# A change to a kernel

A Trainium2 kernel in raw Bass. Each change is traced through the code before it is run; then its result is given, and at the end why.

## The inputs

From the reference program:

~~~python
kernel_name = 'mk_decoder_postln_d1_seqx_r8_f8d048'
~~~

The reference program's inputs, by name, type and shape:

~~~text
x: float32 [32, 56, 128]
ctx_1024: float32 [32, 1500, 128]
L0_attn_Wq: float32 [128, 128]
L0_attn_Wk: float32 [128, 128]
L0_attn_Wv: float32 [128, 128]
L0_attn_Wo: float32 [128, 128]
L0_attn_Ww1: float32 [128, 8]
L0_attn_Ww2: float32 [8, 128]
L0_attn_Wb: float32 [128, 16]
L0_attn_Wf: float32 [128, 16]
L0_attn_delta: float32 [16]
L0_xattn_Wq: float32 [128, 128]
L0_xattn_bq: float32 [128]
L0_xattn_Wk: float32 [128, 128]
L0_xattn_bk: float32 [128]
L0_xattn_Wv: float32 [128, 128]
L0_xattn_bv: float32 [128]
L0_ffn_ln1_g: float32 [128]
L0_ffn_ln1_b: float32 [128]
L0_ffn_w_qkv: float32 [128, 384]
L0_ffn_b_qkv: float32 [384]
L0_ffn_w_o: float32 [128, 128]
L0_ffn_b_o: float32 [128]
L0_ffn_ln2_g: float32 [128]
L0_ffn_ln2_b: float32 [128]
L0_ffn_gate_w: float32 [128, 8]
L0_ffn_gate_b: float32 [8]
L0_ffn_W1: float32 [8, 128, 512]
L0_ffn_b1: float32 [8, 512]
L0_ffn_W2: float32 [8, 512, 128]
L0_ffn_b2: float32 [8, 128]
~~~

## The kernel

This version passes the check below. Parts that the changes do not touch are left out, as marked.

~~~python
from contextlib import ExitStack
import concourse.bass as bass
from concourse import mybir
F32 = mybir.dt.float32
F32R = mybir.dt.float32r
I32 = mybir.dt.int32
ALU = mybir.AluOpType
ACT = mybir.ActivationFunctionType
AX = mybir.AxisListType
NB, NS, D, H = 32, 56, 128, 16
HD = D // H
NT = NB // 2
TP = 2 * NS
NTOK = NB * NS
CH = 4
CW = NTOK // CH
T8 = 8
NK = NS // T8
GB = NB // CH
HB = NB // 2
NCTX = 1500
NCC = 12
CR = NCTX // NCC
QP = 120
NE, FF = 8, 4 * D
FC = FF // 128
NEG = -1.0e30
EPS = 1e-05
UPPER = -(1 << 12)
SCALE_HD = float(HD) ** -0.5
SCALE_D = float(D) ** -0.5
def live(j, n):
    return not isinstance(j, int) or 0 <= j < n
def past(j, r):
    return not isinstance(j, int) or j >= r
def at(i, n):
    return isinstance(i, int) and i == n
def pipeline(eng, n, skew, lo, unroll, body):
    for i in range(lo):
        body(i, i % unroll)
    with eng.Fori(lo // unroll, n // unroll, 1) as r:
        for u in range(unroll):
            body(r * unroll + u, u)
    for i in range(n, n + skew):
        body(i, i % unroll)
def build(nc, a, out):
    ctx = ExitStack()
    with ctx:
        def sb(name, shape, dtype=F32):
            return ctx.enter_context(nc.sbuf_tensor(name, shape, dtype))
        def sem(name):
            return ctx.enter_context(nc.semaphore(name))
        ps = ctx.enter_context(nc.psum_tensor("ps", [128, 8, 512], F32))
        ident = sb("ident", [128, 128])
        blockones = sb("blockones", [128, 128])
        head_win = sb("head_win", [128, 15 * H])
        fc_win = sb("fc_win", [128, 15 * H])
        fc_neg = sb("fc_neg", [128, T8 * H])
        causal8 = sb("causal8", [128, T8])
        half_mask = sb("half_mask", [TP, 2 * HD])
        quad_mask = sb("quad_mask", [128, 4])
        ones_row = sb("ones_row", [1, TP])
        wq = sb("wq", [D, D]); wk = sb("wk", [D, D]); wv = sb("wv", [D, D]); wo = sb("wo", [D, D])
# ... lines 64 to 74 left out
        BVR, BOR, GBR = rows_b[:, 0:D], rows_b[:, D:2 * D], rows_b[:, 2 * D:]
# ... lines 76 to 78 left out
        with nc.sbuf_tensor("early", [128, 2 * NTOK], F32) as early:
            pass
        xh = sb("xh", [D, NTOK], F32R); xl = sb("xl", [D, NTOK], F32R)
        with nc.sbuf_tensor("xT", [D, 4 * FF], F32) as xT:
# ... lines 83 to 92 left out
        class Region:
            def __init__(self, name, size):
                self.t, self.size = sb(name, [128, size]), size
                self.at = 0
            def take(self, n):
                self.at += n
                assert self.at <= self.size, (self.at, self.size)
                return self.t[:, self.at - n:self.at]
            def restart(self, at=0):
                self.at = at
        R1 = Region("R1", 7 * NTOK + 2 * NTOK)
        R2 = Region("R2", NK * NB * NS)
        qT, kT, wT, bwT, fcT, tmpA, tmpB = (R1.take(NTOK) for _ in range(7))
        halves = R1.at
        Tw = R1.take(2 * HB * NS).rearrange("p (h n) -> p h n", h=2)
        Xw = R1.take(2 * HB * NS).rearrange("p (h n) -> p h n", h=2)
        Tq = early[:, :].rearrange("p (h r n) -> p h r n", h=2, r=2)
        E = R2.take(NK * NB * NS).rearrange("p (k n) -> p k n", k=NK)
# ... lines 111 to 116 left out
        ctxr = R1.take(4 * 2 * NCC * D).rearrange("p (r b n) -> p r b n", r=4, b=2)
        ctx_end = R1.at
        cT = R2.take(2 * 2 * NCTX).rearrange("p (r n) -> p r n", r=2)
        px = R2.take(2 * NCTX).rearrange("p (r n) -> p r n", r=2)
# ... lines 121 to 129 left out
        pfT = R1.take(2 * 8 * QP).rearrange("p (r n) -> p r n", r=2)
        vpf = R1.take(4 * 2 * 384).rearrange("p (r b n) -> p r b n", r=4, b=2)
        ofT = R1.take(2 * TP).rearrange("p (r n) -> p r n", r=2)
        h2s = R1.take(4 * TP).rearrange("p (r n) -> p r n", r=4)
# ... lines 134 to 153 left out
        b_ct = sem("b_ct"); b_cta = sem("b_cta"); b_ctd = sem("b_ctd"); b_sc = sem("b_sc"); b_mx = sem("b_mx"); b_m2 = sem("b_m2")
        b_nb = sem("b_nb"); b_exp = sem("b_exp"); b_ptr = sem("b_ptr"); b_pta = sem("b_pta"); b_ptd = sem("b_ptd"); b_pv = sem("b_pv")
        b_rd = sem("b_rd"); b_on = sem("b_on"); b_ont = sem("b_ont"); b_one = sem("b_one"); b_wv = sem("b_wv"); b_y = sem("b_y")
        b_st = sem("b_st"); b_mv = sem("b_mv"); b_ln = sem("b_ln"); b_rs = sem("b_rs"); b_x2 = sem("b_x2"); b_st2 = sem("b_st2")
        b_mv2 = sem("b_mv2"); b_ln2 = sem("b_ln2"); b_rs2 = sem("b_rs2"); b_h = sem("b_h"); b_ht = sem("b_ht"); b_hte = sem("b_hte")
        b_rb = sem("b_rb")
        c_zero = sem("c_zero"); c_hs = sem("c_hs"); c_qkv = sem("c_qkv"); c_q = sem("c_q"); c_km = sem("c_km"); c_vp = sem("c_vp")
        c_sc = sem("c_sc"); c_mx = sem("c_mx"); c_sub = sem("c_sub"); c_exp = sem("c_exp"); c_sum = sem("c_sum"); c_ri = sem("c_ri")
        c_nrm = sem("c_nrm"); c_ptr = sem("c_ptr"); c_pte = sem("c_pte"); c_pv = sem("c_pv"); c_o = sem("c_o"); c_wo = sem("c_wo")
# ... lines 163 to 169 left out
        def tok(t):
            return t[:, 0:NTOK].rearrange("p (b n) -> p b n", n=NS)
        GATES_T, FCT_T = 3, 6
# ... lines 173 to 176 left out
        def _(sp):
# ... lines 178 to 183 left out
            X, F = "L0_xattn_", "L0_ffn_"
# ... lines 185 to 189 left out
            for t, v in ((BQ, a[X + "bq"]), (BK, a[X + "bk"]), (G1, a[F + "ln1_g"]), (B1, a[F + "ln1_b"]), (FQ, bqkv[0]),
                         (FK, bqkv[1]), (FV, bqkv[2]), (G2, a[F + "ln2_g"]), (B2, a[F + "ln2_b"])):
                sp.dma_start(t, v if len(v.shape) == 2 else v.rearrange("(d o) -> d o", o=1)).then_inc(s_w2, 16)
            for lo, v in ((0, a[X + "bv"]), (D, a[F + "b_o"]), (2 * D, a[F + "gate_b"])):
                sp.dma_start(rows[:, lo:lo + v.shape[0]], v.rearrange("(o d) -> o d", o=1)).then_inc(s_w2, 16)
            ctx_v = a["ctx_1024"].rearrange("(i two) (p c) d -> i p two (c d)", two=2, c=NCC)
            sp.wait_ge(s_S, 2 * NS)
            sp.wait_ge(s_K, 2 * (NS - 1))
            for i in range(4):
                sp.dma_start(ctxr[0:CR, i], ctx_v[i]).then_inc(b_ctx[i], 16)
            with sp.Fori(1, NT // 4, 1) as r:
                for u in range(4):
                    sp.wait_ge(b_pv, r * 4 + u - 3)
                    sp.wait_ge(s_S, 2 * NS)
                    sp.dma_start(ctxr[0:CR, u], ctx_v[r * 4 + u]).then_inc(b_ctx[u], 16)
            w1_v = a[F + "W1"]
            w2_v = a[F + "W2"].rearrange("e (c f) d -> e f c d", f=128)
            def expert(e, u):
                sp.dma_start(w1r[:, u, :], w1_v[e]).then_inc(m_w[u], 16)
                sp.dma_start(w2r[:, u], w2_v[e]).then_inc(m_w[u], 16)
            expert(0, 0)
            expert(1, 1)
            with sp.Fori(1, NE // 2, 1) as r:
                for u in range(2):
                    e = r * 2 + u
# ... lines 215 to 223 left out
        NW2 = 20 * 16
        def stat(u, lo, n=1, rows=TP):
            return small[0:rows, u % 4, lo:lo + n]
        ST1, MV1, LN1, RS1, ST2, MV2, LN2, RS2 = 0, 6, 8, 9, 10, 16, 18, 19
        MX, QB, M2, NBI, DEN, RDN, HMX, HSM, HRI = 20, 21, 22, 23, 24, 25, 26, 42, 58
        @block.gpsimd
        def _(pool):
            links = [0]
            def link(ins):
                links[0] += 1
                ins.then_inc(s_link, 1)
                pool.wait_ge(s_link, links[0])
# ... lines 236 to 274 left out
            K, Q = tok(kT), tok(qT)
            pool.wait_ge(s_wk, 8)
            pool.wait_ge(s_ev0, 20)
            for t in range(NS):
                W = T8 * (t // T8 + 1)
# ... lines 280 to 288 left out
            def rstd(var, eps_sum, out, mv, ln, rs, j):
                pool.wait_ge(mv, j + 1)
                nc.gpsimd.tensor_tensor(eps_sum, var, eps_ln[0:TP, :], ALU.add).then_inc(ln, 1)
                pool.wait_ge(ln, j + 1)
                nc.gpsimd.tensor_tensor(out, eps_sum, minus_half[0:TP, :], ALU.pow).then_inc(rs, 1)
# ... lines 294 to 299 left out
            def body_a(i, u):
# ... lines 301 to 313 left out
                if live(j, NT):
                    pool.wait_ge(a_x1, j + 1)
                    nc.gpsimd.tensor_tensor(res[:, bass.ds(j, 1), :].rearrange("p i d -> p (i d)"), stage[0:TP, (u - 3) % 4, 1, :], BVR,
                                            ALU.add).then_inc(a_rb, 1)
            pipeline(pool, NT, 3, 8, 4, body_a)
            def body_b(i, u):
                if live(i, NT):
                    pool.wait_ge(b_qxe, NT)
                    if past(i, 2):
                        pool.wait_ge(b_qt, i - 1)
                    nc.gpsimd.tensor_copy(qxs[:, u % 2, :], qx[:, bass.ts(i, TP)]).then_inc(b_qxs, 1)
                j, v = i - 5, u - 5
                if live(j, NT):
                    x2 = stage[0:TP, v % 4, 1, :]
                    rstd(stat(v, MV1 + 1), stat(v, LN1), stat(v, RS1), b_mv, b_ln, b_rs, j)
                    rstd(stat(v, MV2 + 1), stat(v, LN2), stat(v, RS2), b_mv2, b_ln2, b_rs2, j)
                    pool.wait_ge(b_x2, j + 1)
                    nc.gpsimd.tensor_tensor(res[:, bass.ds(j, 1), :].rearrange("p i d -> p (i d)"), x2, BOR, ALU.add).then_inc(b_rb, 1)
                    nc.gpsimd.tensor_copy(x2n[:, bass.ds(j, 1), :].rearrange("p i d -> p (i d)"), x2).then_inc(b_rb, 1)
            pipeline(pool, NT, 6, 8, 4, body_b)
            pool.wait_ge(b_pv, NT)
            pool.memset(vpf, 0.0).then_inc(c_zero, 1)
            def lower(e, u):
                pool.wait_ge(m_wm, e + 1)
                if past(e, 2):
                    pool.wait_ge(m_hid, CH * FC * (e - 1))
                else:
                    pool.wait_ge(c_hs, NT)
                nc.gpsimd.tensor_tensor(w1l[:, u, :], w1r[:, u, :], w1m[:, u, :], ALU.subtract).then_inc(m_wl, 1)
            def body_c(i, u):
                if live(i, NT):
                    pool.wait_ge(b_hte, NT)
                    if past(i, 4):
                        pool.wait_ge(c_qkv, i - 3)
                    nc.gpsimd.tensor_copy(hs[:, u % 4, :, :].rearrange("p b (r n) -> p b r n", r=2),
                                          xT[:, bass.ts(i, TP)].rearrange("p (b n) -> p b n", b=2).unsqueeze(2)
                                          .broadcast_to([128, 2, 2, NS])).then_inc(c_hs, 1)
                j = i - 5
                if live(j, NT):
                    rstd(stat(u - 5, MV1 + 1), stat(u - 5, LN1), stat(u - 5, RS1), c_mv, c_ln, c_rs, j)
                    pool.wait_ge(c_y, j + 1)
                    pool.wait_ge(b_rb, 2 * NT)
                    nc.gpsimd.tensor_tensor(acc[:, bass.ds(j, 1), :].rearrange("p i d -> p (i d)"), stage[0:TP, (u - 5) % 4, 0, :],
                                            x2n[:, bass.ds(j, 1), :].rearrange("p i d -> p (i d)"), ALU.add).then_inc(c_acc, 1)
                j = i - 2
                if live(j, NT):
                    pool.wait_ge(c_ri, j + 1)
                    p = pf[0:QP, u % 2, :].rearrange("p (h j) -> p h j", h=H)
                    nc.gpsimd.tensor_tensor(p, p, stat(u - 2, HRI, H, QP).unsqueeze(2).broadcast_to([QP, H, NS]),
                                            ALU.mult).then_inc(c_nrm, 1)
                j = i - 6
                if live(j, NT):
                    pool.wait_ge(c_xm, j + 1)
                    nc.gpsimd.tensor_tensor(xl[:, bass.ts(j, TP)], h2s[:, (u - 6) % 4, :], xm[:, u % 2, :],
                                            ALU.subtract).then_inc(c_xl, 1)
                if at(i, NT):
                    lower(0, 0)
                if at(i, NT + 2):
                    lower(1, 1)
            pipeline(pool, NT, 7, 8, 4, body_c)
            with pool.Fori(1, NE // 2, 1) as r:
                for u in range(2):
                    lower(r * 2 + u, u)
            for c in range(CH):
                four = slice(4 * c, 4 * c + 4)
                pool.wait_ge(f_mv, 4 * (c + 1))
                nc.gpsimd.tensor_tensor(gs[:, 1, four], gt[:, 1, four, 1], eps_ln[0:TP, :].broadcast_to([TP, 4]), ALU.add).then_inc(f_ln, 1)
                pool.wait_ge(f_ln, c + 1)
                nc.gpsimd.tensor_tensor(gs[:, 2, four], gs[:, 1, four], minus_half[0:TP, :].broadcast_to([TP, 4]), ALU.pow).then_inc(f_rs, 1)
        @block.scalar
        def _(act):
            def chunk(t, c):
                return t[:, c * CW:(c + 1) * CW]
            for c in range(CH):
                act.wait_ge(s_pe0, 1 + c)
                nc.scalar.copy(chunk(xT, c), ps[:, c, 0:CW]).then_inc(s_ev0, 1)
            for c in range(CH):
# ... lines 391 to 418 left out
            for k in range(NK - 1):
                W = T8 * (k + 1)
# ... lines 421 to 423 left out
            def last_exponentials(c):
                act.wait_ge(s_sub, NK + c)
                e = E[:, NK - 1, c * CW:(c + 1) * CW]
                nc.scalar.activation(e, e, ACT.Exp).then_inc(s_exp, 1)
# ... lines 428 to 437 left out
            def body_a(i, u):
                for c in range(1, CH):
                    if at(i, 3 * (c - 1)):
                        last_exponentials(c)
                if live(i, NT):
# ... lines 443 to 460 left out
                if live(j, NT):
                    act.wait_ge(a_xt, j + 1)
                    nc.scalar.copy(xT[:, bass.ts(j, TP)], ps[:, 7, 0:TP]).then_inc(a_xe, 1)
            pipeline(act, NT, 4, 8, 4, body_a)
            def body_b(i, u):
                if live(i, NT):
                    act.wait_ge(b_qt, i + 1)
# ... lines 468 to 470 left out
                for q in (0, 2, 4):
# ... lines 472 to 476 left out
                    j = i - 4
                    if q == 2 and live(j, NT):
                        act.wait_ge(b_ont, j + 1)
                        if past(j, 2):
# ... lines 481 to 484 left out
                if live(j, NT):
                    for r in range(2):
                        act.wait_ge(b_ptr, 3 * j + r + 1)
                        if r == 0 and past(j, 2):
                            act.wait_ge(b_pv, j - 1)
                        nc.scalar.copy(pxT[0:CR, u % 2, r * 4 * QP:(r + 1) * 4 * QP], ps[0:CR, 5, 0:4 * QP]).then_inc(b_pta, 1)
                j = i - 5
                if live(j, NT):
                    act.wait_ge(s_w2, NW2)
                    act.wait_ge(b_ht, j + 1)
                    nc.scalar.activation(xT[:, bass.ts(j, TP)], ps[:, 7, 384:384 + TP], ACT.Identity, bias=B1,
                                         scale=G1).then_inc(b_hte, 1)
                j = i - 1
                if live(j, NT):
                    act.wait_ge(b_nb, j + 1)
                    if past(j, 2):
                        act.wait_ge(b_ptr, 3 * (j - 1))
                    nc.scalar.activation(px[0:QP, (u - 1) % 2, :].rearrange("p (t n) -> p t n", t=3), ps[0:QP, 0:3, 0:4 * CR],
                                         ACT.Exp, bias=stat(u - 1, NBI, 1, QP), scale=SCALE_D,
                                         accum_out=stat(u - 1, DEN, 1, QP)).then_inc(b_exp, 1)
            pipeline(act, NT, 5, 8, 4, body_b)
            def upper_act(e, u):
                act.wait_ge(s_prep_ev, 4)
                if past(e, 2):
                    act.wait_ge(m_relu, CH * FC * (e - 1))
                nc.scalar.copy(b1e[:, u, :], b1T[:, bass.ds(e * FC, FC)]).then_inc(m_b1, 1)
                act.wait_ge(m_wm, e + 1)
                if past(e, 2):
                    act.wait_ge(m_hid, CH * FC * (e - 1))
                else:
                    act.wait_ge(c_hs, NT)
                nc.scalar.copy(w1h[:, u, :], w1m[:, u, :]).then_inc(m_wh, 1)
            def hidden_act(e, u, c):
                n = e * CH + c
                for f in range(FC):
                    if f == 0:
                        act.wait_ge(m_b1, e + 1)
                        if past(n, 2):
                            act.wait_ge(m_out, n - 1)
                    act.wait_ge(m_hid, n * FC + f + 1)
                    nc.scalar.activation(hid[:, c % 2, f, :], ps[:, 1 + f, 0:CW], ACT.Relu,
                                         bias=b1e[:, u, f:f + 1]).then_inc(m_relu, 1)
            def body_c(i, u):
                if live(i, NT):
                    act.wait_ge(c_qkv, i + 1)
                    if past(i, 2):
                        act.wait_ge(c_sc, i - 1)
                    nc.scalar.activation(qs[:, u % 2, :], ps[:, 0, 0:TP], ACT.Identity, bias=FQ).then_inc(c_q, 1)
                j = i - 5
                if live(j, NT):
                    act.wait_ge(c_ht, j + 1)
                    if past(j, 4):
                        act.wait_ge(c_gt, j - 3)
                        act.wait_ge(c_xl, j - 3)
                    nc.scalar.activation(h2s[:, (u - 5) % 4, :], ps[:, 0, 0:TP], ACT.Identity, bias=B2,
                                         scale=G2).then_inc(c_hte, 1)
                j = i - 2
                if live(j, NT):
                    act.wait_ge(c_ptr, j + 1)
                    if past(j, 2):
                        act.wait_ge(c_pv, j - 1)
                    nc.scalar.copy(pfT[0:TP, u % 2, :].rearrange("p (k n) -> p k n", k=2), ps[0:TP, 5:7, 0:4 * QP]).then_inc(c_pte, 1)
                j = i - 1
                if live(j, NT):
                    act.wait_ge(c_sub, j + 1)
                    p = pf[0:QP, (u - 1) % 2, :]
                    nc.scalar.activation(p, p, ACT.Exp, scale=SCALE_HD).then_inc(c_exp, 1)
                j = i - 3
                if live(j, NT):
                    act.wait_ge(c_pv, j + 1)
                    if past(j, 2):
                        act.wait_ge(c_wo, j - 1)
                    nc.scalar.activation(ofT[:, (u - 3) % 2, :], ps[:, 7, 0:TP], ACT.Identity, bias=FV).then_inc(c_o, 1)
                j = i - 6
                if live(j, NT):
                    act.wait_ge(c_xm, j + 1)
                    nc.scalar.copy(xh[:, bass.ts(j, TP)], xm[:, u % 2, :]).then_inc(c_xh, 1)
                if at(i, NT):
                    upper_act(0, 0)
                if at(i, NT + 2):
                    hidden_act(0, 0, 0)
                if at(i, NT + 4):
                    hidden_act(0, 0, 1)
            pipeline(act, NT, 6, 8, 4, body_c)
            hidden_act(0, 0, 2)
            act.wait_ge(m_link, 12)
            nc.scalar.activation(gs[:, 4, :], gs[:, 4, :], ACT.Exp).then_inc(m_e, 1)
            hidden_act(0, 0, 3)
            upper_act(1, 1)
            for c in range(CH):
                hidden_act(1, 1, c)
            with act.Fori(1, NE // 2, 1) as r:
                for u in range(2):
                    upper_act(r * 2 + u, u)
                    for c in range(CH):
                        hidden_act(r * 2 + u, u, c)
        @block.vector
        def _(dve):
            K, Wv, BW = tok(kT), tok(wT), tok(bwT)
            dve.wait_ge(s_w1, NW1)
            dve.tensor_copy(wb_rep[:, :].rearrange("p (h d) -> p h d", d=HD),
# ... lines 586 to 588 left out
            def cols_of(t, c):
                return t[:, c * CW:(c + 1) * CW]
# ... lines 591 to 602 left out
            def beta_w():
                dve.wait_ge(s_act0, 3)
                dve.scalar_tensor_tensor(bwT[:, :], bwT[:, :], 2.0, wT[:, :], ALU.mult, ALU.mult).then_inc(s_dve0, 1)
                dve.wait_ge(s_dve0, 2)
            def gates():
                dve.wait_ge(s_act0, 6)
                dve.scalar_tensor_tensor(tmpA[:, :], fcT[:, :], 0.0, tmpA[:, :], ALU.min, ALU.subtract).then_inc(s_dve0, 1)
                dve.wait_ge(s_dve0, 3)
                dve.wait_ge(s_first, 1)
                dve.tensor_tensor_scan(fcT[:, :], tmpB[:, :], tmpA[:, :], 0.0, ALU.mult, ALU.add).then_inc(s_dve0, 1)
            def gates_by_query():
                dve.wait_ge(s_fct, 1)
                dve.tensor_copy(fct8[:, :, :], ps[:, 0, FCT0:].rearrange("p (b k) -> p b k", k=NK)).then_inc(s_fct8, 1)
            def step_T(t, half):
                bs = slice(half * HB, (half + 1) * HB)
                if t >= 2:
                    dve.wait_ge(s_K, 2 * (t - 2) + half + 1)
                dve.tensor_tensor(Tw[:, half, 0:HB * t].rearrange("p (b j) -> p b j", j=t), K[:, bs, 0:t],
                                  Wv[:, bs, t:t + 1].broadcast_to([128, HB, t]), ALU.mult).then_inc(s_T, 1)
            def softmax_logits(k):
                W = T8 * (k + 1)
# ... lines 624 to 656 left out
            def softmax_sum(k):
                W = T8 * (k + 1)
                e = E[:, k, :].rearrange("p (b j) -> p b j", j=NS)
                dve.wait_ge(s_exp, k + 1)
                dve.tensor_reduce(rowsum[:, k, :], e[:, :, 0:W], AX.X, ALU.add).then_inc(s_sum, 1)
                dve.wait_ge(s_sum, k + 1)
                dve.reciprocal(rinv[:, k, :], rowsum[:, k, :]).then_inc(s_rinv, 1)
# ... lines 664 to 666 left out
            for t in range(1, NS):
# ... lines 668 to 685 left out
                if t % T8 == 0:
                    softmax_logits(t // T8 - 1)
                if t % T8 == 2 and t > T8:
                    softmax_sum(t // T8 - 1)
            softmax_logits(NK - 1)
# ... lines 691 to 694 left out
            def body_a(i, u):
                for c in range(1, CH):
                    if at(i, 3 * (c - 1) + 1):
                        last_part(c, 1)
                        if c < CH - 1:
# ... lines 700 to 719 left out
                if live(j, NT):
# ... lines 721 to 727 left out
                    dve.bn_aggr(stat(u - 2, MV1, 2), stat(u - 2, ST1, 6)).then_inc(a_mv, 1)
            pipeline(dve, NT, 3, 8, 4, body_a)
            def normalise(i, u):
                j = i - 3
                if live(j, NT):
                    dve.wait_ge(b_exp, j + 1)
                    dve.reciprocal(stat(u - 3, RDN, 1, QP), stat(u - 3, DEN, 1, QP)).then_inc(b_rd, 1)
                    dve.wait_ge(b_rd, j + 1)
                    dve.wait_ge(b_pv, j + 1)
                    if past(j, 2):
                        dve.wait_ge(b_ont, j - 1)
                    dve.tensor_scalar(onx[:, (u - 3) % 2, :], ps[0:QP, 6, 0:D], stat(u - 3, RDN, 1, QP), None,
                                      ALU.mult).then_inc(b_on, 1)
            def residual(i, u, y):
                j = i - 4
                if live(j, NT):
                    dve.wait_ge(b_wv, j + 1)
                    dve.tensor_tensor(y, ps[0:TP, 7, 256:384], res[:, bass.ds(j, 1), :].rearrange("p i d -> p (i d)"), ALU.add).then_inc(b_y, 1)
                    dve.wait_ge(b_y, j + 1)
                    dve.bn_stats(stat(u, ST1, 6), y).then_inc(b_st, 1)
                    dve.wait_ge(s_vev, 2)
                    dve.wait_ge(b_st, j + 1)
                    dve.bn_aggr(stat(u, MV1, 2), stat(u, ST1, 6)).then_inc(b_mv, 1)
            def body_b(i, u):
                y, x2, h = (stage[0:TP, u % 4, k, :] for k in range(3))
                if live(i, NT):
                    dve.wait_ge(b_qte, i + 1)
                    dve.tensor_copy(stat(u, QB, 1, QP), ps[0:QP, 7, TP:TP + 1]).then_inc(b_qb, 1)
                for q in (1, 3, 5):
                    if live(i, NT):
                        dve.wait_ge(b_ct, 6 * i + q + 1)
                        if q == 1 and past(i, 2):
                            dve.wait_ge(b_sc, i - 1)
                        b, t = q // 3, q % 3
# ... lines 762 to 767 left out
                if live(j, NT):
                    dve.wait_ge(b_sc, j + 1)
                    dve.tensor_reduce(stat(u - 1, MX, 1, QP), ps[0:QP, 0:3, 0:4 * CR], AX.XY, ALU.max).then_inc(b_mx, 1)
                    dve.wait_ge(b_mx, j + 1)
                    dve.tensor_scalar(stat(u - 1, M2, 1, QP), stat(u - 1, MX, 1, QP), stat(u - 1, QB, 1, QP), None,
                                      ALU.add).then_inc(b_m2, 1)
                    dve.wait_ge(b_m2, j + 1)
# ... lines 775 to 777 left out
                if live(j, NT):
                    dve.wait_ge(b_ptr, 3 * j + 3)
                    if past(j, 2):
                        dve.wait_ge(b_pv, j - 1)
                    dve.tensor_copy(pxT[0:CR, u % 2, 2 * 4 * QP:], ps[0:CR, 5, 0:4 * QP]).then_inc(b_ptd, 1)
                j = i - 4
                if live(j, NT):
                    dve.wait_ge(b_rs, j + 1)
                    if past(j, 4):
                        dve.wait_ge(b_rb, 2 * (j - 3))
                    dve.tensor_scalar(x2, y, stat(u, MV1), stat(u, RS1), ALU.subtract, ALU.mult).then_inc(b_x2, 1)
                    dve.wait_ge(b_x2, j + 1)
                    dve.bn_stats(stat(u, ST2, 6), x2).then_inc(b_st2, 1)
                    dve.wait_ge(s_vev, 2)
                    dve.wait_ge(b_st2, j + 1)
                    dve.bn_aggr(stat(u, MV2, 2), stat(u, ST2, 6)).then_inc(b_mv2, 1)
                    dve.wait_ge(b_rs2, j + 1)
                    if past(j, 4):
                        dve.wait_ge(b_ht, j - 3)
                    dve.tensor_scalar(h, x2, stat(u, MV2), stat(u, RS2), ALU.subtract, ALU.mult).then_inc(b_h, 1)
            pipeline(dve, NT, 5, 8, 4, body_b)
            def upper(e, u):
                dve.wait_ge(m_w[u], 16 * (e - u) + 32)
                if past(e, 2):
                    dve.wait_ge(m_wh, e - 1)
                    dve.wait_ge(m_wl, e - 1)
                dve.tensor_scalar(w1m[:, u, :].bitcast(I32), w1r[:, u, :].bitcast(I32), UPPER, None,
                                  ALU.bitwise_and).then_inc(m_wm, 1)
            dve.wait_ge(c_zero, 1)
            dve.wait_ge(b_rb, 2 * NT)
            def body_c(i, u):
                if live(i, NT):
                    dve.wait_ge(c_q, i + 1)
                    if past(i, 2):
                        dve.wait_ge(c_sc, i - 1)
                    dve.scalar_tensor_tensor(km[:, u % 2, :, :], ps[:, 0, TP:2 * TP].unsqueeze(1).broadcast_to([128, 4, TP]), FK,
                                             quad_mask[:, :].unsqueeze(2).broadcast_to([128, 4, TP]), ALU.add, ALU.mult)\
                        .then_inc(c_km, 1)
                    if past(i, 4):
                        dve.wait_ge(c_pv, i - 3)
                    dve.tensor_tensor(vpf[0:TP, u % 4, :, :].rearrange("p b (k c) -> p b k c", c=48)[:, :, :, 0:2 * HD],
                                      ps[0:TP, 0, 2 * TP:2 * TP + 2 * D].rearrange("p (b k c) -> p b k c", b=2, c=2 * HD),
                                      half_mask[:, :].unsqueeze(1).unsqueeze(1).broadcast_to([TP, 2, 8, 2 * HD]),
                                      ALU.mult).then_inc(c_vp, 1)
                j = i - 4
                y, h = stage[0:TP, u % 4, 0, :], stage[0:TP, u % 4, 2, :]
                if live(j, NT):
                    dve.wait_ge(c_wo, j + 1)
                    if past(j, 4):
                        dve.wait_ge(c_acc, j - 3)
                    dve.tensor_tensor(y, ps[0:TP, 7, 128:256], res[:, bass.ds(j, 1), :].rearrange("p i d -> p (i d)"), ALU.add).then_inc(c_y, 1)
                    dve.wait_ge(c_y, j + 1)
                    dve.bn_stats(stat(u, ST1, 6), y).then_inc(c_st, 1)
                    dve.wait_ge(s_vev, 2)
                    dve.wait_ge(c_st, j + 1)
                    dve.bn_aggr(stat(u, MV1, 2), stat(u, ST1, 6)).then_inc(c_mv, 1)
                j = i - 6
                if live(j, NT):
                    dve.wait_ge(c_hte, j + 1)
                    if past(j, 2):
                        dve.wait_ge(c_xl, j - 1)
                        dve.wait_ge(c_xh, j - 1)
                    dve.tensor_scalar(xm[:, u % 2, :].bitcast(I32), h2s[:, (u - 6) % 4, :].bitcast(I32), UPPER, None,
                                      ALU.bitwise_and).then_inc(c_xm, 1)
                j = i - 1
# ... lines 843 to 852 left out
                                      .broadcast_to([QP, 4, 4, NS]), ALU.subtract).then_inc(c_sub, 1)
                j = i - 4
                if live(j, NT):
                    dve.wait_ge(c_rs, j + 1)
                    if past(j, 4):
                        dve.wait_ge(c_ht, j - 3)
                    dve.tensor_scalar(h, y, stat(u, MV1), stat(u, RS1), ALU.subtract, ALU.mult).then_inc(c_h, 1)
                j = i - 6
                if live(j, NT):
                    dve.wait_ge(c_gt, j + 1)
                    dve.tensor_tensor(lg[:, bass.ds(j, 1), :].rearrange("p i d -> p (i d)"), ps[0:TP, 0, 480:480 + NE], GBR, ALU.add).then_inc(c_lg, 1)
                j = i - 1
                if live(j, NT):
                    dve.wait_ge(c_exp, j + 1)
                    dve.tensor_reduce(stat(u - 1, HSM, H, QP), p.rearrange("p (h j) -> p h j", j=NS), AX.X, ALU.add).then_inc(c_sum, 1)
                    dve.wait_ge(c_sum, j + 1)
                    dve.reciprocal(stat(u - 1, HRI, H, QP), stat(u - 1, HSM, H, QP)).then_inc(c_ri, 1)
            for i in range(8):
                body_c(i, i % 4)
            for e in range(2):
                upper(e, e)
            with dve.Fori(8 // 4, NT // 4, 1) as r:
                for u in range(4):
                    body_c(r * 4 + u, u)
            for i in range(NT, NT + 6):
                body_c(i, i % 4)
            links = [0]
            def link(ins):
                links[0] += 1
                ins.then_inc(m_link, 1)
                dve.wait_ge(m_link, links[0])
            dve.wait_ge(c_lg, NT)
            def wide(x):
                return x.unsqueeze(2).broadcast_to([TP, NT, NE])
            iota_w = iota8[:, :].unsqueeze(1).broadcast_to([TP, NT, NE])
            eq, val, one1, l2, one2 = (gt[:, k, :, :] for k in range(5))
            def largest(logits, top, one):
                link(dve.tensor_reduce(top, logits, AX.X, ALU.max))
                link(dve.tensor_tensor(eq, logits, wide(top), ALU.is_equal))
                link(dve.scalar_tensor_tensor(val, eq, -float(NE), iota_w, ALU.mult, ALU.add))
                link(dve.tensor_reduce(gs[:, 5, :], val, AX.X, ALU.min))
                link(dve.tensor_tensor(one, val, wide(gs[:, 5, :]), ALU.is_equal))
            largest(lg[:, :, :], gs[:, 0, :], one1)
# ... lines 896 to 898 left out
            dve.wait_ge(m_e, 1)
            link(dve.tensor_scalar(gs[:, 2, :], gs[:, 4, :], 1.0, None, ALU.add))
            link(dve.reciprocal(gs[:, 3, :], gs[:, 2, :]))
            link(dve.tensor_tensor(gs[:, 2, :], gs[:, 4, :], gs[:, 3, :], ALU.mult))
# ... lines 903 to 919 left out
            def weigh(e, c):
                n = e * CH + c
                dve.wait_ge(m_out, n + 1)
                if past(n, CH):
                    dve.wait_ge(m_acc, 4 * (n - 3))
                for k in range(4):
                    t = acc[:, 4 * c + k, :]
                    dve.scalar_tensor_tensor(t, ps[0:TP, 5 + c % 2, k * D:(k + 1) * D],
                                             ew[:, 4 * c + k, bass.ds(e, 1)], t, ALU.mult, ALU.add).then_inc(m_acc, 1)
            def spread(c):
                dve.wait_ge(m_ewt, c + 1)
                dve.tensor_copy(ewT[:, c * CW:(c + 1) * CW], ps[0:NE, 7 * (1 - c % 2), 0:CW]).then_inc(m_ewe, 1)
            def second_bias(c):
                dve.wait_ge(m_b2, c + 1)
                dve.wait_ge(m_acc, 4 * (c + 1))
                t = acc[:, 4 * c:4 * c + 4, :]
                dve.tensor_tensor(t, t, ps[0:TP, 7 * (1 - c % 2), :].rearrange("p (i d) -> p i d", d=D), ALU.add).then_inc(m_acc0, 1)
# ... lines 937 to 952 left out
            for u in range(2):
                upper(3 + u, 1 - u)
                for c in range(CH):
                    weigh(2 + u, c)
            with dve.Fori(2, NE // 2 - 1, 1) as r:
                for u in range(2):
                    upper(r * 2 + u + 1, 1 - u)
# ... lines 960 to 968 left out
        def _(pe):
# ... lines 970 to 975 left out
            def project(w, src, bank, evacuated, need):
                for c in range(CH):
                    pe.wait_ge(evacuated, need + c)
                    pe.matmul(ps[0:w.shape[1], bank + c, 0:CW], w, src[0:w.shape[0], c * CW:(c + 1) * CW],
                              start=True, stop=True).then_inc(s_pe0, 1)
# ... lines 981 to 991 left out
            def gates_by_query_pe():
                pe.wait_ge(s_dve0, 4)
                F = fcT[:, :].rearrange("p (b k t) -> p b k t", k=NK, t=T8)
                for t in range(T8):
                    mm = pe.matmul(ps[:, 0, FCT0:], fc_win[:, (7 - t) * H:(15 - t) * H], F[:, :, :, t],
                                   start=(t == 0), stop=(t == T8 - 1))
                mm.then_inc(s_fct, 1)
                pe.wait_ge(s_fct8, 1)
            def reduce_U(t, half):
                pe.wait_ge(s_T, 2 * (t - 1) + half + 1)
                if t == FCT_T and half == 0:
                    gates_by_query_pe()
                for c in range(2):
                    mm = pe.matmul(ps[:, 2 * half + c, 0:GB * t], blockones[:, :],
                                   Tw[:, half, c * GB * t:(c + 1) * GB * t], start=True, stop=True)
                mm.then_inc(s_U, 1)
            def reduce_S(t, half):
                k, W = t // T8, T8 * (t // T8 + 1)
                if t % T8 == 0 and k > 0:
                    pe.wait_ge(s_Sev, k)
                pe.wait_ge(s_Tq, 2 * t + half + 1)
# ... lines 1013 to 1040 left out
            def body_a(i, u):
# ... lines 1042 to 1076 left out
                if live(j, NT):
# ... lines 1078 to 1080 left out
                    pe.transpose(ps[:, 7, 0:TP], stage[0:TP, (u - 3) % 4, 1, :], ident[0:TP, 0:TP]).then_inc(a_xt, 1)
            pipeline(pe, NT, 4, 8, 4, body_a)
            pe.wait_ge(a_pt, NT)
            pe.wait_ge(a_o, NT)
            pe.wait_ge(a_y, NT)
            pe.wait_ge(b_qxe, NT)
            def outputs_b(j, uj, q):
                if live(j, NT):
# ... lines 1089 to 1091 left out
                    else:
                        pe.wait_ge(b_ptd, j + 1)
                    if q == 0 and past(j, 1):
                        pe.wait_ge(b_on, j)
                    for c in range(4 * q, 4 * q + 4):
                        for b in range(2):
# ... lines 1098 to 1100 left out
                    if q == 2:
                        mm.then_inc(b_pv, 1)
            def body_b(i, u):
                v = u % 2
                if live(i, NT):
                    pe.wait_ge(b_qxs, i + 1)
                    if not isinstance(i, int) or i >= 6:
                        pe.wait_ge(b_hte, i - 5)
                    if live(i - 5, NT):
                        pe.wait_ge(b_y, i - 4)
                    pe.matmul(ps[:, 7, 0:TP], xw[:, 2, :], qxs[:, v, :], start=True, stop=True)
                    for b in range(2):
# ... lines 1113 to 1115 left out
                for q in range(6):
# ... lines 1117 to 1129 left out
                    if live(j, NT):
                        if q == 0:
# ... lines 1132 to 1134 left out
                            if past(j, 1):
                                pe.wait_ge(b_exp, j)
                        w = (u - 1) % 2
                        mm = pe.matmul(ps[64 * b:64 * b + NS, t, 0:4 * CR], qts[:, w, b * NS:(b + 1) * NS],
# ... lines 1139 to 1141 left out
                    j = i - 4
                    if q == 2 and live(j, NT):
                        pe.wait_ge(b_on, j + 1)
                        if live(i, NT):
                            pe.wait_ge(b_qte, i + 1)
                            pe.wait_ge(b_qb, i + 1)
                        else:
                            pe.wait_ge(b_hte, i - 5)
                        pe.transpose(ps[:, 7, 128:128 + QP], onx[:, v, :], ident[0:QP, 0:QP]).then_inc(b_ont, 1)
                    if q == 2:
                        outputs_b(i - 3, u - 3, 2)
                    if q == 4 and live(j, NT):
                        pe.wait_ge(b_one, j + 1)
                        pe.matmul(ps[0:TP, 7, 256:384], oxT[:, v, :], xwvT[:, :], start=True, stop=True).then_inc(b_wv, 1)
                for r in range(3):
                    j = i - 2
                    if live(j, NT):
                        pe.wait_ge(b_exp, j + 1)
                        if r > 0:
                            pe.wait_ge(b_pta, 2 * j + r)
                        elif past(j, 1):
                            pe.wait_ge(b_ptd, j)
                        for k in range(4):
                            c = 4 * r + k
                            mm = pe.transpose(ps[0:CR, 5, k * QP:(k + 1) * QP], px[0:QP, v, c * CR:(c + 1) * CR],
                                              ident[0:QP, 0:QP])
                        mm.then_inc(b_ptr, 1)
                    if r > 0:
                        outputs_b(i - 2, u - 2, r - 1)
                    j = i - 5
                    if r == 0 and live(j, NT):
                        pe.wait_ge(b_h, j + 1)
                        if live(i - 4, NT):
                            pe.wait_ge(b_y, i - 3)
                        elif past(j, 1):
                            pe.wait_ge(b_hte, j)
                        pe.transpose(ps[:, 7, 384:384 + TP], stage[0:TP, (u - 5) % 4, 2, :], ident[0:TP, 0:TP]).then_inc(b_ht, 1)
            pipeline(pe, NT, 5, 8, 4, body_b)
            def hidden(e, u, c):
                n = e * CH + c
                if c == 0:
                    pe.wait_ge(m_wl, e + 1)
                    pe.wait_ge(m_wh, e + 1)
                for f in range(FC):
                    if past(n, 1):
                        pe.wait_ge(m_relu, FC * (n - 1) + f + 1)
                    for part, (w, x) in enumerate(((w1h, xh), (w1h, xl), (w1l, xh))):
                        mm = pe.matmul(ps[:, 1 + f, 0:CW], w[:, u, f * 128:(f + 1) * 128],
                                       x[:, c * CW:(c + 1) * CW], start=(part == 0), stop=(part == 2))
                    mm.then_inc(m_hid, 1)
            def outputs(e, u, c):
                n = e * CH + c
                if c == 0:
                    pe.wait_ge(m_w[u], 16 * (e - u) + 32)
                pe.wait_ge(m_relu, FC * (n + 1))
                if past(n, 2):
                    pe.wait_ge(m_acc, 4 * (n - 1))
                for k in range(4):
                    for f in range(FC):
                        mm = pe.matmul(ps[0:TP, 5 + c % 2, k * D:(k + 1) * D], hid[:, c % 2, f, k * TP:(k + 1) * TP],
                                       w2r[:, u, f, :], start=(f == 0), stop=(f == FC - 1))
                mm.then_inc(m_out, 1)
            def scores_c(j, u, b):
                for g in range(4):
                    rs = slice(32 * g, 32 * g + 32)
                    mm = pe.matmul(ps[64 * b:64 * b + NS, 1 + g, 0:4 * NS], qs[rs, u % 2, b * NS:(b + 1) * NS],
                                   km[rs, u % 2, :, b * NS:(b + 1) * NS], start=True, stop=True,
                                   tile_position=(32 * g, 64 * b))
                if b == 1:
                    mm.then_inc(c_sc, 1)
            def body_c(i, u):
                v = u % 2
                if live(i, NT):
                    pe.wait_ge(c_hs, i + 1)
                    if past(i, 1):
                        pe.wait_ge(c_q, i)
                        pe.wait_ge(c_km, i)
                        pe.wait_ge(c_vp, i)
                    if live(i - 6, NT):
                        pe.wait_ge(c_hte, i - 5)
                    if live(i - 7, NT):
                        pe.wait_ge(c_lg, i - 6)
                    h1 = hs[:, u % 4, :, 0:NS]
                    pe.matmul(ps[:, 0, 0:TP], wqkv[:, 0:D], h1, start=True, stop=True)
                    pe.matmul(ps[:, 0, TP:2 * TP], wqkv[:, D:2 * D], h1, start=True, stop=True)
                    for b in range(2):
                        mm = pe.matmul(ps[0:TP, 0, 2 * TP + b * D:2 * TP + (b + 1) * D], hs[:, u % 4, b, :], wqkv[:, 2 * D:3 * D],
                                       start=True, stop=True)
                    mm.then_inc(c_qkv, 1)
                j = i - 1
# ... lines 1232 to 1272 left out
                if live(j, NT):
# ... lines 1274 to 1278 left out
                    for b in range(2):
                        for s in range(2):
                            for g in range(4):
                                k = 2 * g + s
                                mm = pe.matmul(ps[32 * g:32 * g + 32, 7, b * NS:(b + 1) * NS],
                                               vpf[0:TP, (u - 3) % 4, b, g * 96 + s * 32:g * 96 + s * 32 + 32],
                                               pfT[0:TP, w, k * QP + 64 * b:k * QP + 64 * b + NS],
                                               start=(s == 0), stop=(s == 1), tile_position=(0, 32 * g))
                    mm.then_inc(c_pv, 1)
                if at(i, NT + 2):
                    pe.wait_ge(c_sub, NT)
                    pe.wait_ge(c_xh, 4)
                    pe.wait_ge(c_xl, 4)
                    hidden(0, 0, 0)
                if at(i, NT + 4):
                    pe.wait_ge(c_xh, 8)
                    pe.wait_ge(c_xl, 8)
                    hidden(0, 0, 1)
                    pe.wait_ge(c_pte, NT)
                    outputs(0, 0, 0)
            pipeline(pe, NT, 6, 8, 4, body_c)
            def spread_pe(c):
                for i in range(4):
                    mm = pe.transpose(ps[0:NE, 7 * (1 - c % 2), i * TP:(i + 1) * TP], ew[:, 4 * c + i, :], ident[0:TP, 0:TP])
                mm.then_inc(m_ewt, 1)
            def second_bias_pe(c):
                for i in range(4):
                    t = 4 * c + i
                    mm = pe.matmul(ps[0:TP, 7 * (1 - c % 2), i * D:(i + 1) * D], ewT[:, t * TP:(t + 1) * TP], b2_nat[:, :],
                                   start=True, stop=True)
                mm.then_inc(m_b2, 1)
            pe.wait_ge(c_xh, NT)
            pe.wait_ge(c_xl, NT)
            pe.wait_ge(c_lg, NT)
            pe.wait_ge(c_y, NT)
            hidden(0, 0, 2)
            outputs(0, 0, 1)
            pe.wait_ge(m_ew, 1)
# ... lines 1317 to 1333 left out
            for c in range(2, CH):
                hidden(1, 1, c)
                outputs(1, 1, c - 1)
            with pe.Fori(1, NE // 2, 1) as r:
                for u in range(2):
                    for c in range(CH):
# ... lines 1340 to 1345 left out
_INS = ["x", "ctx_1024"] + ["L0_attn_" + n for n in ("Wq", "Wk", "Wv", "Wo", "Ww1", "Ww2", "Wb", "Wf", "delta")] + \
# ... lines 1347 to 1349 left out
def kernel(**inputs):
    import numpy as _np
    import concourse.bacc as _bacc
    from concourse import mybir as _mybir
    from concourse.bass_utils import run_bass_kernel_spmd as _run
    nc = _bacc.Bacc("TRN2", target_bir_lowering=False, num_devices=1)
    arrays, args = {}, {}
    for name in _INS:
        v = _np.ascontiguousarray(inputs[name])
        arrays["in_" + name] = v
        args[name] = nc.dram_tensor("in_" + name, v.shape, _mybir.dt.from_np(v.dtype), kind="ExternalInput").ap()
    o = nc.dram_tensor("out_0", (NB, NS, D), _mybir.dt.float32, kind="ExternalOutput").ap()
# ... lines 1362 to 1365 left out
~~~

## The check

Each version is built for the chip and then run in the instruction-level simulator with its race detector on. The run must end, and the outputs must be finite and agree with the reference within bounds. A version can fail by a data race, a semaphore race, a deadlock, NaN or inf, wrong values, a read of memory that it has not written, or a refusal by the build. The simulator fills memory that was never written with NaN and refuses most reads of bytes that still belong to an earlier tile.

## Change 1, to the kernel above

~~~diff
--- before.py
+++ after.py
@@ -26,6 +26,7 @@
 FC = FF // 128
 NEG = -1.0e30
 EPS = 1e-05
+FILL = 4
 UPPER = -(1 << 12)
 SCALE_HD = float(HD) ** -0.5
 SCALE_D = float(D) ** -0.5
@@ -35,14 +36,16 @@
     return not isinstance(j, int) or j >= r
 def at(i, n):
     return isinstance(i, int) and i == n
-def pipeline(eng, n, skew, lo, unroll, body):
-    for i in range(lo):
+def pipeline(eng, n, skew, lo, unroll, body, first=0, following=None):
+    for i in range(first, lo):
         body(i, i % unroll)
     with eng.Fori(lo // unroll, n // unroll, 1) as r:
         for u in range(unroll):
             body(r * unroll + u, u)
     for i in range(n, n + skew):
         body(i, i % unroll)
+        if following and 0 <= i - n - 1 < FILL:
+            following(i - n - 1)
 def build(nc, a, out):
     ctx = ExitStack()
     with ctx:
@@ -330,9 +333,6 @@
                     pool.wait_ge(b_x2, j + 1)
                     nc.gpsimd.tensor_tensor(res[:, bass.ds(j, 1), :].rearrange("p i d -> p (i d)"), x2, BOR, ALU.add).then_inc(b_rb, 1)
                     nc.gpsimd.tensor_copy(x2n[:, bass.ds(j, 1), :].rearrange("p i d -> p (i d)"), x2).then_inc(b_rb, 1)
-            pipeline(pool, NT, 6, 8, 4, body_b)
-            pool.wait_ge(b_pv, NT)
-            pool.memset(vpf, 0.0).then_inc(c_zero, 1)
             def lower(e, u):
                 pool.wait_ge(m_wm, e + 1)
                 if past(e, 2):
@@ -341,8 +341,11 @@
                     pool.wait_ge(c_hs, NT)
                 nc.gpsimd.tensor_tensor(w1l[:, u, :], w1r[:, u, :], w1m[:, u, :], ALU.subtract).then_inc(m_wl, 1)
             def body_c(i, u):
+                if at(i, 0):
+                    pool.wait_ge(b_pv, NT - 1)
+                    pool.memset(vpf, 0.0).then_inc(c_zero, 1)
                 if live(i, NT):
-                    pool.wait_ge(b_hte, NT)
+                    pool.wait_ge(b_hte, i + 1)
                     if past(i, 4):
                         pool.wait_ge(c_qkv, i - 3)
                     nc.gpsimd.tensor_copy(hs[:, u % 4, :, :].rearrange("p b (r n) -> p b r n", r=2),
@@ -370,7 +373,8 @@
                     lower(0, 0)
                 if at(i, NT + 2):
                     lower(1, 1)
-            pipeline(pool, NT, 7, 8, 4, body_c)
+            pipeline(pool, NT, 6, 8, 4, body_b, following=lambda k: body_c(k, k))
+            pipeline(pool, NT, 7, 8, 4, body_c, first=FILL)
             with pool.Fori(1, NE // 2, 1) as r:
                 for u in range(2):
                     lower(r * 2 + u, u)
@@ -502,7 +506,6 @@
                     nc.scalar.activation(px[0:QP, (u - 1) % 2, :].rearrange("p (t n) -> p t n", t=3), ps[0:QP, 0:3, 0:4 * CR],
                                          ACT.Exp, bias=stat(u - 1, NBI, 1, QP), scale=SCALE_D,
                                          accum_out=stat(u - 1, DEN, 1, QP)).then_inc(b_exp, 1)
-            pipeline(act, NT, 5, 8, 4, body_b)
             def upper_act(e, u):
                 act.wait_ge(s_prep_ev, 4)
                 if past(e, 2):
@@ -565,7 +568,8 @@
                     hidden_act(0, 0, 0)
                 if at(i, NT + 4):
                     hidden_act(0, 0, 1)
-            pipeline(act, NT, 6, 8, 4, body_c)
+            pipeline(act, NT, 5, 8, 4, body_b, following=lambda k: body_c(k, k))
+            pipeline(act, NT, 6, 8, 4, body_c, first=FILL)
             hidden_act(0, 0, 2)
             act.wait_ge(m_link, 12)
             nc.scalar.activation(gs[:, 4, :], gs[:, 4, :], ACT.Exp).then_inc(m_e, 1)
@@ -795,7 +799,6 @@
                     if past(j, 4):
                         dve.wait_ge(b_ht, j - 3)
                     dve.tensor_scalar(h, x2, stat(u, MV2), stat(u, RS2), ALU.subtract, ALU.mult).then_inc(b_h, 1)
-            pipeline(dve, NT, 5, 8, 4, body_b)
             def upper(e, u):
                 dve.wait_ge(m_w[u], 16 * (e - u) + 32)
                 if past(e, 2):
@@ -803,8 +806,6 @@
                     dve.wait_ge(m_wl, e - 1)
                 dve.tensor_scalar(w1m[:, u, :].bitcast(I32), w1r[:, u, :].bitcast(I32), UPPER, None,
                                   ALU.bitwise_and).then_inc(m_wm, 1)
-            dve.wait_ge(c_zero, 1)
-            dve.wait_ge(b_rb, 2 * NT)
             def body_c(i, u):
                 if live(i, NT):
                     dve.wait_ge(c_q, i + 1)
@@ -815,6 +816,8 @@
                         .then_inc(c_km, 1)
                     if past(i, 4):
                         dve.wait_ge(c_pv, i - 3)
+                    if at(i, 0):
+                        dve.wait_ge(c_zero, 1)
                     dve.tensor_tensor(vpf[0:TP, u % 4, :, :].rearrange("p b (k c) -> p b k c", c=48)[:, :, :, 0:2 * HD],
                                       ps[0:TP, 0, 2 * TP:2 * TP + 2 * D].rearrange("p (b k c) -> p b k c", b=2, c=2 * HD),
                                       half_mask[:, :].unsqueeze(1).unsqueeze(1).broadcast_to([TP, 2, 8, 2 * HD]),
@@ -822,6 +825,7 @@
                 j = i - 4
                 y, h = stage[0:TP, u % 4, 0, :], stage[0:TP, u % 4, 2, :]
                 if live(j, NT):
+                    dve.wait_ge(b_rb, 2 * NT)
                     dve.wait_ge(c_wo, j + 1)
                     if past(j, 4):
                         dve.wait_ge(c_acc, j - 3)
@@ -867,15 +871,11 @@
                     dve.tensor_reduce(stat(u - 1, HSM, H, QP), p.rearrange("p (h j) -> p h j", j=NS), AX.X, ALU.add).then_inc(c_sum, 1)
                     dve.wait_ge(c_sum, j + 1)
                     dve.reciprocal(stat(u - 1, HRI, H, QP), stat(u - 1, HSM, H, QP)).then_inc(c_ri, 1)
-            for i in range(8):
-                body_c(i, i % 4)
+            pipeline(dve, NT, 5, 8, 4, body_b, following=lambda k: body_c(k, k))
+            dve.wait_ge(b_pv, NT)
             for e in range(2):
                 upper(e, e)
-            with dve.Fori(8 // 4, NT // 4, 1) as r:
-                for u in range(4):
-                    body_c(r * 4 + u, u)
-            for i in range(NT, NT + 6):
-                body_c(i, i % 4)
+            pipeline(dve, NT, 6, 8, 4, body_c, first=FILL)
             links = [0]
             def link(ins):
                 links[0] += 1
@@ -1176,7 +1176,6 @@
                         elif past(j, 1):
                             pe.wait_ge(b_hte, j)
                         pe.transpose(ps[:, 7, 384:384 + TP], stage[0:TP, (u - 5) % 4, 2, :], ident[0:TP, 0:TP]).then_inc(b_ht, 1)
-            pipeline(pe, NT, 5, 8, 4, body_b)
             def hidden(e, u, c):
                 n = e * CH + c
                 if c == 0:
@@ -1211,6 +1210,14 @@
                     mm.then_inc(c_sc, 1)
             def body_c(i, u):
                 v = u % 2
+                if at(i, 0):
+                    pe.wait_ge(b_exp, NT)
+                if at(i, 2):
+                    pe.wait_ge(b_ptd, NT)
+                    pe.wait_ge(b_on, NT)
+                if at(i, 3):
+                    pe.wait_ge(b_hte, NT)
+                    pe.wait_ge(b_y, NT)
                 if live(i, NT):
                     pe.wait_ge(c_hs, i + 1)
                     if past(i, 1):
@@ -1296,7 +1303,8 @@
                     hidden(0, 0, 1)
                     pe.wait_ge(c_pte, NT)
                     outputs(0, 0, 0)
-            pipeline(pe, NT, 6, 8, 4, body_c)
+            pipeline(pe, NT, 5, 8, 4, body_b, following=lambda k: body_c(k, k))
+            pipeline(pe, NT, 6, 8, 4, body_c, first=FILL)
             def spread_pe(c):
                 for i in range(4):
                     mm = pe.transpose(ps[0:NE, 7 * (1 - c % 2), i * TP:(i + 1) * TP], ew[:, 4 * c + i, :], ident[0:TP, 0:TP])
~~~

### Trace

**1. Hunks in order.**
- `FILL = 4`; `pipeline` gains `first` and `following`. The tail calls `following(i - n - 1)` after `body(i)`.
- Pool: the up-front `b_pv` wait and `vpf` memset move into `body_c(0)`, with `NT - 1` instead of `NT`. The `hs` copy waits `b_hte >= i + 1` instead of `NT`.
- Act: `body_c(0..3)` goes into the tail of `body_b`.
- DVE: the same. The `c_zero` wait moves before the first `vpf` write and `b_rb` to the `j = i - 4` block. `upper(0..1)` moves from after `body_c(7)` to after `body_c(3)`, behind `b_pv >= NT`.
- PE: the same interleave. New waits at i = 0 (`b_exp`), 2 (`b_ptd`, `b_on`) and 3 (`b_hte`, `b_y`).

**2. Trip order.** NT = 16. With skew 5 the tail is i = 16..20, and `following` fires for i = 17..20 with k = 0..3. PE, Act and DVE each run b16, b17, c0, b18, c1, b19, c2, b20, c3. Pool has skew 6 and adds b21, whose j values (16) are dead. The second pipeline starts at 4, giving c4..c7, the loop over r = 2..3 (c8..c15), and the tail. No trip is lost or doubled, and `body_c(k, k)` equals `k % 4` for k < 4. All closures called are defined before the moved `pipeline` lines.

**3. Does c0 on Pool stall b17 elsewhere?** Pool c0 waits `b_pv >= 15`. PE raises it in `outputs_b(i - 3, u - 3, 2)` with i = 17, j = 14, which is PE b17, before PE c0. PE b17 at that point needs `b_ptd` 15 (DVE b16) and `b_on` 14 (DVE b16). It also needs `b_hte` 12, already given by Act b16. DVE b16 ends with `b_rs2` 13 from Pool b17 (`j = i - 5 = 12`), ahead of Pool c0. Had the wait been NT, the count would come from PE b18, behind PE c0, which needs `c_hs >= 1` from Pool: a cycle. The value 15 avoids it.

**4. Does Pool's lag of five close a cycle later?** DVE b17 needs `b_rs` 14 from Pool b18, behind Pool c0, which depends on no DVE c trip. DVE b18 needs `b_rs` 15 from Pool b19, behind Pool c1. Pool c1 has only the `hs` copy live, with `b_hte >= 2`. DVE b19 needs `b_rs` 16 from Pool b20, behind Pool c2, which has `j = i - 2 = 0` and waits `c_ri >= 1`. That comes from DVE c1, which stands before DVE b19. DVE c1 needs `c_exp` 1 (Act c1) and the scores of PE c1. Those stand behind b18 trips fed by DVE b17 and b18. Pool c3 needs `c_ri` 2 from DVE c2, issued after DVE b19, which Pool b20 has already released. Acyclic.

**5. PE and Act tails.** PE b18 needs `b_on` 15 and `b_h` 14 (DVE b17), and `b_one` 15 from Act b18, which follows Act c0; Act c0 needs only `c_qkv` 1. PE b19 needs `b_on` 16 and `b_h` 15 (DVE b18), and `b_one` 16 from Act b19. Act b19 is behind Act c1, which needs `c_sub` 1 from DVE c1. DVE c1 stands behind DVE b18, not b19. PE b20 needs `b_h` 16 from DVE b19, and Act b20 (`b_ht` 16) follows Act c2 with `c_sub` 2 from DVE c2. No back edge. The partly hidden PE and DVE `body_c` lines are not printed.

**6. The new PE waits.** `b_exp` 16 is raised in Act b16 (j = i - 1). `b_ptd` 16 is DVE b17, `b_on` 16 is DVE b18, `b_y` 16 is DVE b19 and `b_hte` 16 is Act b20. Each lies before the same-numbered c trip that needs it, so none can wait for ever.

**7. PSUM banks.** Could a c trip write a bank still being read?
- Bank 0: QKV at c0. Phase b reads banks 0:3 last in Act's exp; `b_exp >= NT` covers it, and `b_mx` precedes that through the bias.
- Banks 1–4: `scores_c` at c1. Banks 1 and 2 close by `b_exp`. The context-transpose lines are partly unseen, but no live context trip follows i = 15. The last b scores consume the evacuated `cT`.
- Banks 5, 6: c2. Act's copies of bank 5 are closed by `pe.wait_ge(b_pta, 2 * j + r)` in b17, the third by `b_ptd` 16. Bank 6 is read by `normalise`, closed by `b_on` 16.
- Bank 7: the first c writer is the PV of c3 (j = i - 3). Its readers end with `b_y`, `b_hte`, and `b_one`, which precedes `b_wv`.

The Trainium skill's PSUM page says any two engines on one bank and quadrant collide, reads included. For bank 0, Act's `c_q` read precedes DVE's `km` read by `dve.wait_ge(c_q, i + 1)`, and the next QKV waits `c_q`, `c_km`, `c_vp`.

**8. `vpf` and `b_pv >= 15`.** `vpf` and `ctxr` are both taken from R1. Each `ctxr` slot is 2·12·128 = 3072 floats, and slot 3 begins 9216 past the start of `ctxr`. Context 15 lives in slot 3 and is the only one possibly unread at count 15. The restart lines between are left out. `vpf` needs 3072 floats after `pfT`'s 1920; with a restart at 0 it spans 1920..4992. Even with another 3808 floats of c buffers ahead (`hs` 896, `qs` 224, `km` 896, `pf` 1792) it would end at 8800, below 9216. Not provable from print, but nothing printed contradicts it.

**9. `hs`, `qs`, `km`, `pf`.** Their placement is also left out, so whether `hs` overlaps a b buffer such as `px`, read in PE b17's last loop, cannot be settled. No printed line shows such an overlap.

**10. Initialisation and removed waits.** DVE's first `vpf` write follows `c_zero`, and `km` before it waits only `c_q`, adequate as `km` is not `vpf`. `res` is read at c4 after `b_rb >= 32`. Pool finishes those increments in b20, before c3. `hs` copies columns `bass.ts(i, TP)` of `xT`, and `b_hte >= i + 1` covers exactly those columns; later Act writes touch other columns.

**11. Shared scratch.** c1..c3 use `HMX`, `HSM`, `HRI` (26 up), while b uses 0..25 of `small`: disjoint. `stage` and `ST1` are first written by c4, after b's last DVE trip and behind `c_wo` 1 from PE c4. `h2s` is first written at c5.

**12. `upper` earlier.** It waits `m_w[u] >= 32` from the unguarded expert loads and `b_pv >= 16`. DVE c3 has already required `c_q` 4, itself behind PE's `b_hte` and `b_y` waits, so b's readers are finished. `w1h` and `w1l` still wait `c_hs >= NT`. Each semaphore keeps a single incrementing engine.

**13. Weighing.** Deadlock is the natural fault here, and the staggered counts resolve it. The riskiest access is the early `vpf` memset beside context 15, ordered by `pool.wait_ge(b_pv, NT - 1)`, with a layout that fits slot 3 staying clear. The remaining doubt is the unprinted aliasing. The forecast is a pass.

Verdict before the run: it passes the check (chance of passing: 80 in 100).

### Result

The version passed the check.

## Why change 1 passed

A near version failed with a data race:

~~~text
PsumBankConflict: PSUM bank conflict (core 0): PE WRITE(ps) and the earlier Activation READ(ps) both use PSUM bank 7, partitions 0-31, and nothing orders them: the earlier instruction is Activation instruction #260 and engine PE is only synchronized with Activation instructions through #259.
Prior Instruction I-1990 : ACT Activation wait:S[b_ht]>=16 out=[dt.float32@xT_set+1680:[[2048, 128], [1, 112]]] in=[dt.float32@ps_set+3968:[[4096, 128], [1, 112]], dt.float32@cols_set+3:[[9, 128], [1, 1]], dt.float32@cols_set+2:[[9, 128], [1, 1]], 0] func=ActivationFunctionType.Identity  update:S[b_hte]++1
[cut]
~~~

From that version to this one:

~~~diff
--- before.py
+++ after.py
@@ -1217,5 +1217,5 @@
                     pe.wait_ge(b_on, NT)
                 if at(i, 3):
-                    pe.wait_ge(b_hte, NT - 1)
+                    pe.wait_ge(b_hte, NT)
                     pe.wait_ge(b_y, NT)
                 if live(i, NT):
~~~

The change lets body_c trips start inside body_b's tail, and bank 7 is the tightest place. Before it, Pool's `pool.wait_ge(b_hte, NT)` stood before every `hs` copy, so PE's `pe.wait_ge(c_hs, i + 1)` put all its c writes behind the last b read. Now that wait is `i + 1`; at PE c3, the `hs` copies behind `c_hs` 4 wait directly only for `b_hte` 4.

PE runs b20, then c3. In b20 it transposes trip 15 into `ps[:, 7, 384:384 + TP]`. Act reads that in its own b20 and raises `b_hte` to 16. The c3 trip then issues the attention-value matmuls (`c_pv`), which write `ps[32 * g:32 * g + 32, 7, ...]`. `pe.wait_ge(b_hte, NT)` at `at(i, 3)` orders them behind that read.

The near version waits `NT - 1`. Its message shows the unordered reader: `wait:S[b_ht]>=16`, output `xT_set+1680` (15 × 112), input `ps_set+3968` (7 × 512 + 384). That is trip 15, Activation #260, with PE synchronized only through #259. The writer's line is cut; likely it is c3's first matmul group on partitions 0-31. Different columns do not help: by the message and the Trainium skill's PSUM page, one bank and quadrant suffices.

On a chip. No chip run of this version is shown, and a pass in the simulator leaves that open.

The trace in hindsight. The forecast was right. Steps 6 and 7 decided it: they place `b_hte` 16 in Act b20 and the first c write of bank 7 in c3, with readers ending at `b_y` and `b_hte`. Steps 3 to 5 recount correctly: `b_pv` 15 comes from PE b17, and 16 would come from PE b18, behind PE c0. Steps 7, 8 and 9 rested partly on left-out lines: the context-transpose banks, the region restarts and the placement of `hs`. The pass settles those for the simulator's check only. Step 13 put the most risk on the `vpf` memset; the near run shows a one-count slip at bank 7 failing, while a slip at the memset is not run.

To carry over. When a later phase is started inside an earlier one's tail and a wait for all trips becomes a wait per trip, check for each PSUM bank that the new phase's first write waits for the old phase's last read, counted to the final trip, by bank and quadrant and not by column.
